# A change to a kernel

A Trainium2 kernel in raw Bass. Each change is traced through the code before it is run; then its result is given, and at the end why.

## The inputs

From the reference program:

~~~python
kernel_name = 'mk_conv_preact_d4_conv_nchw96_45f794'
~~~

The reference program's inputs, by name, type and shape:

~~~text
x: float32 [2, 96, 48, 48]
L0_conv_in_proj_w: float32 [384, 96]
L0_conv_conv_w: float32 [192, 1, 3, 3]
L0_conv_conv_b: float32 [192]
L0_conv_x_proj_w: float32 [4, 38, 192]
L0_conv_dt_proj_w: float32 [4, 192, 6]
L0_conv_dt_proj_b: float32 [4, 192]
L0_conv_A_log: float32 [4, 192, 16]
L0_conv_Ds: float32 [4, 192]
L0_conv_ln_g: float32 [192]
L0_conv_ln_b: float32 [192]
L0_conv_c1_w: float32 [384, 192, 1, 1]
L0_conv_c1_b: float32 [384]
L0_conv_bn1_g: float32 [384]
L0_conv_bn1_b: float32 [384]
L0_conv_bn1_m: float32 [384]
L0_conv_bn1_v: float32 [384]
L0_conv_c2_w: float32 [384, 1, 3, 3]
L0_conv_c2_b: float32 [384]
L0_conv_bn2_g: float32 [384]
L0_conv_bn2_b: float32 [384]
L0_conv_bn2_m: float32 [384]
L0_conv_bn2_v: float32 [384]
L0_conv_c3_w: float32 [96, 384, 1, 1]
L0_conv_c3_b: float32 [96]
L0_conv_se1_w: float32 [48, 96]
L0_conv_se1_b: float32 [48]
L0_conv_se2_w: float32 [96, 48]
L0_conv_se2_b: float32 [96]
L1_conv_weight: float32 [96, 96, 96]
L1_conv_bias: float32 [96]
L1_conv_mask: float32 [96, 96, 96]
L2_conv_diff_metric: float32 [96, 2, 2]
L3_conv_conv0_w: float32 [32, 32, 3, 3]
L3_conv_conv0_b: float32 [32]
L3_conv_conv05_w: float32 [64, 64, 1, 1]
L3_conv_conv05_b: float32 [64]
L3_conv_conv1_w: float32 [64, 64, 1, 1]
L3_conv_conv1_b: float32 [64]
L3_conv_conv2_w: float32 [96, 96, 3, 3]
L3_conv_conv2_b: float32 [96]
L3_conv_alpha_w1: float32 [8, 32]
L3_conv_alpha_b1: float32 [8]
L3_conv_alpha_w2: float32 [1, 8]
L3_conv_alpha_b2: float32 [1]
L3_conv_gfreq_w1: float32 [8, 32]
L3_conv_gfreq_b1: float32 [8]
L3_conv_gfreq_w2: float32 [128, 8]
L3_conv_gfreq_b2: float32 [128]
L3_conv_gsp_w1: float32 [8, 32]
L3_conv_gsp_b1: float32 [8]
L3_conv_gsp_w2: float32 [64, 8]
L3_conv_gsp_b2: float32 [64]
L3_conv_gfft_w1: float32 [8, 32]
L3_conv_gfft_b1: float32 [8]
L3_conv_gfft_w2: float32 [128, 8]
L3_conv_gfft_b2: float32 [128]
~~~

## The kernel

This version passes the check below. Parts that the changes do not touch are left out, as marked.

~~~python
from contextlib import ExitStack
import math
import numpy as np
import concourse.bass as bass
from concourse import mybir
F32 = mybir.dt.float32
BF16 = mybir.dt.bfloat16
I32 = mybir.dt.int32
ALU = mybir.AluOpType
ACT = mybir.ActivationFunctionType
AX = mybir.AxisListType
B, C, H, W = 2, 96, 48, 48
L = H * W
E = 2 * C
T = B * E // 128
R, N = 6, 16
K = 4
CH = 8 * W
NC = L // CH
BANK = 512
SEG = 2 * CH
NSEG = L // SEG
PW = W + 2
LOG_FLOOR = math.log(1e12)
C1 = C + 1
PAIR_ROWS = (C // 2 + 1) * C
PT = -(-PAIR_ROWS // 128)
# ... lines 28 to 30 left out
UH = W // 2 + 1
class Steps:
    def __init__(self, eng, sem):
        self.eng, self.sem, self.n = eng, sem, 0
# ... lines 35 to 38 left out
def space(nc, ctx, tag):
    numbers = []
    def sb(name, shape, dt=F32):
        return ctx.enter_context(nc.sbuf_tensor(f"{tag}_{name}", shape, dt))
    def sem(name):
        s = ctx.enter_context(nc.semaphore(f"{tag}_{name}"))
        numbers.append(s.num)
        return s
# ... lines 47 to 57 left out
def by_image(ap):
    return ap.rearrange("p (h w) -> p h w", w=W)
def interior(pad, border=1):
    return pad[:, border:border + H, border:border + W]
def scan_order(ap, k):
    v = ap[:, ::-1] if k % 2 else ap
    return v.rearrange("p (w h) -> p h w", h=H) if k >= 2 else v.rearrange("p (h w) -> p h w", w=W)
def banks(ps, first, count):
    return ps[:, first * BANK:(first + count) * BANK].rearrange("p (c n) -> p c n", n=BANK)[:, :, 0:CH]
# ... lines 67 to 70 left out
def group_norm(nc, tag, X, ps, gavg, st, outs, eps=1e-5):
    with ExitStack() as ctx:
        sb, sem = space(nc, ctx, tag)
# ... lines 74 to 78 left out
        block = ctx.enter_context(nc.Block())
# ... lines 80 to 106 left out
        def _(pe):
            pe.wait_ge(s_stat, B)
            pe.matmul(ps[0:C, 0:B], gavg[:, :], mv[:, :, 0], start=True, stop=True).then_inc(s_mean, 1)
            pe.wait_ge(s_spread, 1)
            pe.matmul(ps[0:C, BANK:BANK + B], gavg[:, :], sq[:, :], start=True, stop=True).then_inc(s_var, 1)
        @block.scalar
        def _(act):
            act.wait_ge(s_inv, 1)
            act.activation(rstd[:, :], t1[:, :], ACT.Sqrt).then_inc(s_root, 1)
def load(nc, tag, pairs):
    with ExitStack() as ctx:
        _, sem = space(nc, ctx, tag)
        s_in = sem("in")
        block = ctx.enter_context(nc.Block())
        @block.sync
        def _(sp):
            for dst, src in pairs:
                sp.dma_start(dst, src).then_inc(s_in, 16)
            sp.wait_ge(s_in, 16 * len(pairs))
def l0_project(nc, a, XG, ps, XI, Z, ahead):
    with ExitStack() as ctx:
        sb, sem = space(nc, ctx, "l0p")
# ... lines 129 to 134 left out
        s_in, s_pad, s_mm, s_ev, s_silu, s_tap, s_first, s_prod, s_sum = map(
            sem, "in pad mm ev silu tap first prod sum".split())
# ... lines 137 to 139 left out
        block = ctx.enter_context(nc.Block())
        parts = [[(0, 128, 0, 0)], [(0, 64, 128, 0), (64, 128, 0, 1)], [(0, 128, 64, 1)]]
        @block.sync
        def _(sp):
            sp.dma_start(w_in[:, :], a["w_in"]).then_inc(s_in, 16)
            sp.dma_start(cw[:, :, :], a["cw"]).then_inc(s_in, 16)
            sp.dma_start(cb[:, :], a["cb"]).then_inc(s_in, 16)
            for dst, src in ahead:
                sp.dma_start(dst, src).then_inc(s_ahead, 16)
            sp.wait_ge(s_in, 48)
            sp.wait_ge(s_ahead, 16 * len(ahead))
        @block.tensor
        def _(pe):
            pe.wait_ge(s_in, 48)
            for j in range(2 * T):
                half, t = divmod(j, T)
                for c in range(NC):
                    q = j * NC + c
                    if q >= 8:
                        pe.wait_ge(s_ev, q - 7)
                    for lo, hi, w0, b in parts[t]:
                        mm = pe.matmul(ps[lo:hi, (q % 8) * BANK:(q % 8) * BANK + CH],
                                       w_in[:, half * E + w0:half * E + w0 + hi - lo],
                                       XG[:, b, c * CH:(c + 1) * CH], start=True, stop=True)
                    mm.then_inc(s_mm, 1)
        @block.scalar
        def _(act):
            act.wait_ge(s_pad, T)
            act.wait_ge(s_in, 48)
            for j in range(2 * T):
                half, t = divmod(j, T)
                for c in range(NC):
                    q = j * NC + c
                    act.wait_ge(s_mm, q + 1)
                    src = ps[:, (q % 8) * BANK:(q % 8) * BANK + CH]
                    if half:
                        act.copy(Z[:, t, c * CH:(c + 1) * CH], src).then_inc(s_ev, 1)
                    else:
                        act.copy(pad[:, t, 1 + 8 * c:9 + 8 * c, 1:1 + W],
                                 src.rearrange("p (h w) -> p h w", w=W)).then_inc(s_ev, 1)
                if not half:
                    act.wait_ge(s_ev, NC * (j + 1))
                    for i in range(SUMS[t] + 1):
# ... lines 183 to 186 left out
                        dst = prod[:, g % 2, :] if i else acc[:, t, :]
                        act.activation(by_image(dst), pad[:, t, dy:dy + H, dx:dx + W], ACT.Copy,
                                       scale=cw[:, t, i:i + 1]).then_inc(s_prod if i else s_first, 1)
            for t in range(T):
                act.wait_ge(s_tap, sum(own[:t + 1]))
                act.activation(XI[:, t, :], acc[:, t, :], ACT.Silu, bias=cb[:, t:t + 1]).then_inc(s_silu, 1)
            act.wait_ge(s_silu, T)
        @block.vector
        def _(dve):
# ... lines 196 to 198 left out
            for t in range(T):
# ... lines 200 to 202 left out
                dst = by_image(acc[:, t, :])
                for n, i in enumerate(range(SUMS[t] + 1, TAPS)):
                    dy, dx = divmod(i, 3)
                    if n:
                        dve.wait_ge(s_tap, sum(own[:t]) + n)
                    dve.scalar_tensor_tensor(dst, pad[:, t, dy:dy + H, dx:dx + W], cw[:, t, i:i + 1], dst,
                                             ALU.mult, ALU.add).then_inc(s_tap, 1)
        @block.gpsimd
        def _(pool):
            for t in range(T):
                for n in range(SUMS[t]):
                    g = sum(SUMS[:t]) + n
                    if not n:
                        pool.wait_ge(s_first, t + 1)
                    else:
# ... lines 218 to 417 stand in the diff
        NR, NHV, NHP, NCB = 6, 2, 4, 4
        AHEAD = 3
        dlt, v, S, y = (sb(n, [128, 2, SEG]) for n in ("dlt", "v", "S", "y"))
        Bp, Cp = (sb(n, [3 * B * N, 2, SEG], BF16) for n in ("Bp", "Cp"))
        sel = sb("sel", [3 * B * N, 2, N * 128], BF16)
        na = sb("na", [128, 2, 2 * N])
        r = sb("r", [128, NR, SEG])
        h = sb("h", [128, N, SEG])
        hcv = sb("hcv", [128, NHV, SEG])
        hcp = sb("hcp", [128, NHP, SEG])
        cb = sb("cb", [128, NCB, SEG])
        floor = sb("floor", [128, 1])
        s_in = [sem(f"in{i}") for i in range(2)]
# ... lines 431 to 433 left out
        s_scan, s_ub, s_hv, s_hp, s_y, s_evac = map(sem, ("scan", "ub", "hv", "hp", "y", "evac"))
        s_own, s_shared, s_tanh, s_w, s_b, s_c, s_S, s_init = map(
            sem, ("own", "shared", "tanh", "w", "b", "c", "S", "init"))
        PB, PC, PY = 0, SEG, 3 * BANK
        PDA = (5 * BANK, 8 * BANK - SEG)
        MID = SEG - BANK
        block = ctx.enter_context(nc.Block())
        U = T * K * NSEG
# ... lines 442 to 449 left out
        def place(u):
            t, k = divmod(u // NSEG, K)
            return t, k, u % NSEG * SEG
# ... lines 453 to 462 left out
        def _(sp):
            def loads(u):
                t, k, c0 = place(u)
# ... lines 466 to 470 left out
                sp.dma_start(dlt[:, i, :], d["dlt"][t * K + k, :, c0:c0 + SEG]).then_inc(s_in[i], 16)
                sp.dma_start(na[:, i, :], d["na"][t * K + k]).then_inc(s_in[i], 16)
                sp.dma_start(Bp[:, i, :], d["bc"][k, 0, :, c0:c0 + SEG]).then_inc(s_in[i], 16)
                sp.dma_start(v[:, i, :], d["v"][t * K + k, :, c0:c0 + SEG]).then_inc(s_in[i], 16)
                sp.dma_start(Cp[:, i, :], d["bc"][k, 1, :, c0:c0 + SEG]).then_inc(s_in[i], 16)
            loads(0)
            for j in range(J):
                u, n = divmod(j, N)
                if by_pool(j):
                    t, k, c0 = place(u)
# ... lines 481 to 489 left out
            for i in range(2):
                sp.wait_ge(s_in[i], 16 * NLOAD * U // 2)
# ... lines 492 to 495 left out
        def _(pe):
            def spread(rows, at, j, done):
                i, n = (j // N) % 2, j % N
                t = j // (N * NSEG * K)
                for lo, hi in pieces(at):
                    mm = pe.matmul(ps[:, lo:hi], sel[:, t % 2, n * 128:(n + 1) * 128], rows[:, i, lo - at:hi - at],
                                   start=True, stop=True)
                mm.then_inc(done, 1)
# ... lines 504 to 514 left out
            def c_rows(j):
                if j:
                    pe.wait_ge(s_hv, dve_steps(j))
                pe.wait_ge(s_ub, min(j + AHEAD + 1, J))
                spread(Cp, PC, j, s_c)
            def add_y(j):
# ... lines 521 to 529 left out
                for lo, hi in pieces(PY):
                    mm = pe.matmul(ps[:, lo:hi], ident[:, :], hc[:, lo - PY:hi - PY],
                                   start=(n == 0), stop=(n == N - 1))
                mm.then_inc(s_y, 1)
# ... lines 534 to 651 left out
        sb, sem = space(nc, ctx, "l0n")
# ... lines 653 to 661 left out
        s_in, s_dve, s_mean, s_yc, s_sq, s_var, s_eps, s_inv, s_root, s_rep, s_n, s_aff, s_add = map(
            sem, "in dve mean yc sq var eps inv root rep n aff add".split())
# ... lines 664 to 668 left out
        block = ctx.enter_context(nc.Block())
# ... lines 670 to 715 left out
        def _(act):
            for t in range(T):
                act.wait_ge(s_yc, NC * (t + 1))
                act.activation(sq[:, t, :], iv[:, t, :], ACT.Square).then_inc(s_sq, 1)
            act.wait_ge(s_in, 64)
            for c in range(NC):
                act.wait_ge(s_inv, c + 1)
                act.activation(root[:, c * CH:(c + 1) * CH], root[:, c * CH:(c + 1) * CH], ACT.Sqrt).then_inc(s_root, 1)
            for q in range(NC * T):
                c, t = divmod(q, T)
                act.wait_ge(s_n, q + 1)
                ch = yk[:, t, c * CH:(c + 1) * CH]
                act.activation(ch, ch, ACT.Identity, scale=gb[:, t, 0:1], bias=gb[:, t, 1:2]).then_inc(s_aff, 1)
# ... lines 729 to 782 left out
        sb, sem = space(nc, ctx, "l0f")
# ... lines 784 to 796 left out
        block = ctx.enter_context(nc.Block())
# ... lines 798 to 926 left out
        def _(pool):
            for j in range(B * OT):
                for n in range(SUMS[j]):
                    g = pool_before[j] + n
                    if not n:
                        pool.wait_ge(s_first, j + 1)
                    else:
                        pool.wait_ge(s_sum, g)
                    pool.wait_ge(s_prod, g + 1)
                    pool.tensor_tensor(acc[:, j % 3, :], acc[:, j % 3, :], prod[:, g % 2, :], ALU.add
                                       ).then_inc(s_sum, 1)
def l1_pairs(nc, a, ps, X, pad, d):
    with ExitStack() as ctx:
        sb, sem = space(nc, ctx, "l1")
        wa = sb("wa", [128, PT, C])
        bias = sb("bias", [C, 1])
        rows, p = sb("rows", [C, B, PW, W]), sb("p", [C, B, L])
        base = sb("base", [128, 3, L])
# ... lines 945 to 947 left out
        s_w, s_edge, s_sum, s_sump, s_p, s_prod, s_used, s_out = map(
            sem, "w edge sum sump p prod used out".split())
# ... lines 950 to 955 left out
        block = ctx.enter_context(nc.Block())
# ... lines 957 to 980 left out
        def _(pool):
            pool.wait_ge(s_edge, 1)
            box(Steps(pool, s_sump), pool, 1)
        @block.scalar
        def _(act):
            for b, s_box in enumerate((s_sum, s_sump)):
                act.wait_ge(s_box, 4)
                act.mul(p[:, b, :], p[:, b, :], 1.0 / 9.0).then_inc(s_p, 1)
                act.wait_ge(s_p, b + 1)
                for lo, n in ((0, C), (C, 1), (C1, C), (C1 + C, 1), (2 * C1, 128 + C - 2 * C1)):
                    act.dma_start(d["po"][b, lo:lo + n, :], p[0:n, b, :]).then_inc(s_po[b], 16)
            for b in range(B):
                act.wait_ge(s_po[b], 80)
# ... lines 994 to 1020 left out
        def _(pe):
            pe.wait_ge(s_w, 32)
            with pe.Fori(0, B) as b:
                pe.wait_ge(s_out, b + 1)
                for i in range(PT):
                    pe.wait_ge(s_prod, b * PT + i + 2)
                    for c in range(NC):
                        mm = pe.matmul(ps[0:C, c * BANK:c * BANK + CH], wa[0:height[i], i, :],
                                       prod[0:height[i], i % 3, c * CH:(c + 1) * CH],
                                       start=(i == 0), stop=(i == PT - 1))
                    mm.then_inc(s_used, 1)
# ... lines 1032 to 1039 left out
    al = 0.65
# ... lines 1041 to 1055 left out
        lo = g * C
# ... lines 1057 to 1062 left out
        sb, sem = space(nc, ctx, "l2")
# ... lines 1064 to 1069 left out
        rows = sb("rows", [128, DT, HH + 2 * RAD, DW])
# ... lines 1071 to 1073 left out
        s_in, s_edge, s_dve, s_r2, s_q, s_ex, s_root, s_kern, s_diag, s_tap, s_ptap, s_pe, s_sum, s_all, s_back = map(
            sem, "in edge dve r2 q ex root kern diag tap ptap pe sum all back".split())
        s_prod = sem("prod")
        s_rows = [sem(f"rows{i}") for i in range(DT)]
        block = ctx.enter_context(nc.Block())
# ... lines 1079 to 1081 left out
        def _(sp):
            sp.dma_start(yg[:, :, :], a["grid"]).then_inc(s_in, 16)
            sp.dma_start(dm[:, :, :], a["dm"]).then_inc(s_in, 16)
            for tl, p0, ch0, n, b, hf in pieces:
                sp.wait_ge(s_edge, b + 1)
                sp.dma_start(rows[p0:p0 + n, tl, :, :],
                             pad[ch0:ch0 + n, b, hf * HH:hf * HH + HH + 2 * RAD, :]).then_inc(s_rows[tl], 16)
            for tl, p0, ch0, n, b, hf in pieces:
                sp.wait_ge(s_all, tl + 1)
                sp.dma_start(back[ch0:ch0 + n, b, hf * HL:(hf + 1) * HL], acc[p0:p0 + n, tl, :]).then_inc(s_back, 16)
            sp.wait_ge(s_in, 32)
# ... lines 1093 to 1207 left out
O_SP, O_AL, O_FR, O_FF = 0, 2 * C3, 2 * C3 + 1, 2 * C3 + 1 + 4 * C3
GO = O_FF + 4 * C3
BC = B * C3
# ... lines 1211 to 1214 left out
        sb, sem = space(nc, ctx, "l3g")
# ... lines 1216 to 1218 left out
        one = sb("one", [1, C3])
# ... lines 1220 to 1226 left out
        al = sb("al", [BC, 1])
# ... lines 1228 to 1233 left out
        block = ctx.enter_context(nc.Block())
# ... lines 1235 to 1260 left out
        def _(pool):
            pool.memset(G0[:, :, :, :], 0.0).then_inc(s_zero, 1)
# ... lines 1263 to 1338 left out
        sb, sem = space(nc, ctx, "l3f")
# ... lines 1340 to 1349 left out
        s_in, s_one, s_mm, s_ev, s_z, s_m, s_dve, s_v, s_out = map(sem, "in one mm ev z m dve v out".split())
        s_mst = sem("mst")
        block = ctx.enter_context(nc.Block())
        @block.sync
        def _(sp):
            sp.dma_start(e11[:, :], a["e11"]).then_inc(s_in, 16)
            for i in range(2):
                sp.wait_ge(s_v, i + 1)
                sp.dma_start(d["V"][:, i, :, :], M[:, i, :, :]).then_inc(s_out, 16)
            sp.wait_ge(s_m, 1)
            sp.dma_start(d["M"].rearrange("p u i k -> p (u i k)"), Mz[:, :, :, :].rearrange("p u i k -> p (u i k)")
                         ).then_inc(s_mst, 16)
            sp.wait_ge(s_mst, 16)
            sp.wait_ge(s_in, 16)
            sp.wait_ge(s_out, 32)
# ... lines 1365 to 1459 left out
def l3_inverse(nc, a, ps, X, G0, w0g, d):
    with ExitStack() as ctx:
        sb, sem = space(nc, ctx, "l3i")
# ... lines 1463 to 1473 left out
        s_b0, s_in, s_V, s_edge, s_mm, s_ev, s_sum, s_root, s_fst, s_cf, s_pst, s_c2, s_x = map(
            sem, "b0 in V edge mm ev sum root fst cf pst c2 x".split())
        s_cp = [sem(f"cp{b}") for b in range(B)]
        NIN = 6
        block = ctx.enter_context(nc.Block())
# ... lines 1479 to 1516 left out
        def _(sp):
# ... lines 1518 to 1531 left out
            for b in range(B):
# ... lines 1533 to 1536 left out
                sp.dma_start(interior(cat[C3:2 * C3, b, :, :]),
                             d["o"][0, :, rows, :].rearrange("h c w -> c h w")).then_inc(s_cp[b], 16)
# ... lines 1539 to 1543 left out
        def _(pool):
            pool.memset(cat[:, :, :, :], 0.0).then_inc(s_edge, 1)
        @block.tensor
        def _(pe):
            def bank_free(q):
                if q >= 8 + n_act:
                    pe.wait_ge(s_x, q - 7 - n_act)
# ... lines 1551 to 1553 left out
            for i, job in enumerate(phases):
# ... lines 1555 to 1560 left out
                for mms, rows, _, _ in job:
                    bank_free(q)
                    for lhsT, rhs, at, n, start, stop in mms:
                        mm = pe.matmul(ps[0:rows, (q % 8) * BANK + at:(q % 8) * BANK + at + n], lhsT, rhs,
                                       start=start, stop=stop)
                    mm.then_inc(s_mm, 1)
                    q += 1
            pe.wait_ge(s_cf, 16 * B)
            for b in range(B):
                pe.wait_ge(s_cp[b], 16)
                for c in range(NC):
                    bank_free(q)
                    for i in range(TAPS):
                        dy, dx = divmod(i, 3)
                        mm = pe.matmul(ps[0:C, (q % 8) * BANK:(q % 8) * BANK + CH], w2[:, i, :],
                                       cat[:, b, dy + 8 * c:dy + 8 * c + 8, dx:dx + W], start=(i == 0),
                                       stop=(i == TAPS - 1))
                    mm.then_inc(s_c2, 1)
                    q += 1
        @block.scalar
        def _(act):
            def root(b):
                rows = slice(C3 * b, C3 * b + C3)
                act.wait_ge(s_sum, b + 1)
                act.activation(P2[:, rows, :], P2[:, rows, :], ACT.Sqrt, scale=1.0 / (H * W)).then_inc(s_root, 1)
# ... lines 1586 to 1588 left out
            for job in phases:
                for mms, rows, dst, fn in job:
                    act.wait_ge(s_mm, q + 1)
                    n = mms[-1][2] + mms[-1][3]
                    src = ps[0:rows, (q % 8) * BANK:(q % 8) * BANK + n]
# ... lines 1594 to 1596 left out
                    else:
                        act.activation(dst, src, fn).then_inc(s_ev, 1)
# ... lines 1599 to 1603 left out
        def _(dve):
            for b in range(B):
                rows = slice(C3 * b, C3 * b + C3)
                dve.wait_ge(s_ev, squares[b])
                dve.tensor_tensor(P2[:, rows, :], O[:, rows, 0, :], O[:, rows, 1, :], ALU.add).then_inc(s_sum, 1)
            dve.wait_ge(s_in, 16 * NIN)
            for q in range(B * NC):
                b, c = divmod(q, NC)
                dve.wait_ge(s_c2, q + 1)
                xs = X[:, b, c * CH:(c + 1) * CH]
                o = ((n_act + q) % 8) * BANK
                dve.scalar_tensor_tensor(xs, ps[0:C, o:o + CH], b2[:, :], xs, ALU.add, ALU.add).then_inc(s_x, 1)
def l3(nc, a, ps, X, gavg, st):
    d = {"g": nc.dram_tensor("g3", (2 * C3, B, L), F32).ap(), "V": nc.dram_tensor("V", (BC, 2, H, H), F32).ap(),
         "M": nc.dram_tensor("M", (BC, H, 2, UH), F32).ap(), "o": nc.dram_tensor("o3", (2, H, BC, W), F32).ap()}
    with ExitStack() as ctx:
        sb, _ = space(nc, ctx, "l3")
        w0g = sb("w0g", [3 * C3, B, 3, C3])
        G0 = sb("G0", [3 * C3, B, PW, W])
        with ExitStack() as spectral:
            sb1, _ = space(nc, spectral, "l3w")
# ... lines 1625 to 1638 left out
def program(nc, a, x, out, layers=(0, 1, 2, 3)):
    with ExitStack() as ctx:
        sb, _ = space(nc, ctx, "net")
        ps = ctx.enter_context(nc.psum_tensor("ps", [128, 8 * BANK], F32))
        X = sb("X", [C, B, L])
# ... lines 1644 to 1648 left out
        pairs = nc.dram_tensor("pairs", (128, PT, C), F32).ap()
        if 0 in layers:
            d = {"dlt": nc.dram_tensor("dlt", (K * T, 128, L), F32).ap(),
                 "v": nc.dram_tensor("v", (K * T, 128, L), F32).ap(),
                 "y": nc.dram_tensor("y", (K * T, 128, L), F32).ap(),
                 "na": nc.dram_tensor("na", (K * T, 128, 2 * N), F32).ap(),
                 "cf": nc.dram_tensor("cf", (K, 2 * T, N, L), F32).ap(),
                 "pairs": pairs, "bc": nc.dram_tensor("bc", (K, 2, 3 * B * N, L), BF16).ap()}
            with ExitStack() as l0:
                sb0, _ = space(nc, l0, "l0")
                Z = sb0("Z", [128, T, L])
# ... lines 1660 to 1673 stand in the diff
                l0_norm(nc, a, ps, Z, Y, d, [(whole(w[n]), a[n]) for n in w])
                l0_ffn(nc, ps, X, Y, Z, w)
        if 1 in layers:
            with ExitStack() as l1:
                pad = space(nc, l1, "l1g")[0]("pad", [C, B, PW, PW])
                group_norm(nc, "gn1", X, ps, gavg, st, [interior(pad[:, b, :, :]) for b in range(B)])
                d = {"pairs": pairs, "po": nc.dram_tensor("po", (B, 128 + C, L), F32).ap()}
                l1_pairs(nc, a, ps, X, pad, d)
        if 2 in layers:
            with ExitStack() as l2:
                pad = space(nc, l2, "l2g")[0]("pad", [C, B, DW, DW])
# ... lines 1685 to 1689 left out
def row_tiles(x):
    x = np.concatenate([x] * B, axis=0)
    return np.ascontiguousarray(np.moveaxis(x.reshape(T, 128, *x.shape[1:]), 0, 1))
def layout(v):
    f = np.float32
    a = {}
    c = np.arange(C)
    a["gavg"] = ((c[:, None] // 3 == c[None, :] // 3) / 3).astype(f)
    a["ident"] = np.eye(128, dtype=f)
    p = "L0_conv_"
    a["w_in"] = np.ascontiguousarray(v[p + "in_proj_w"].T)
    a["cw"] = row_tiles(v[p + "conv_w"].reshape(E, TAPS))
    a["cb"] = row_tiles(v[p + "conv_b"])
# ... lines 1703 to 1724 stand in the diff
        for b in range(B):
            for n in range(N):
                sel[t, :, b, n, n, image[t] == b] = 1
    a["sel"] = sel.reshape(T, 3 * B * N, N * 128).astype(mybir.dt.np(BF16))
    a["Ds"] = row_tiles(np.ascontiguousarray(v[p + "Ds"].T))
    a["gb"] = row_tiles(np.stack([v[p + "ln_g"], v[p + "ln_b"]], 1))
    avg = np.zeros((128, 7, 128), f)
    for i, (src, dst) in enumerate(((0, 0), (1, 0), (0, 1), (1, 1), (2, 1), (1, 2), (2, 2))):
        avg[:, i] = (image[src][:, None] == image[dst][None, :]) / E
    a["avg"] = avg
# ... lines 1735 to 1742 left out
                                                "c2_b", "bn2_g", "bn2_b", "bn2_m", "bn2_v")], 1))
    a["c3b"] = v[p + "c3_b"].reshape(C, 1)
    a["se1"] = np.ascontiguousarray(v[p + "se1_w"].T)
    a["se2"] = np.ascontiguousarray(v[p + "se2_w"].T)
    seb = np.zeros((C, 2), f)
    seb[0:C // 2, 0], seb[:, 1] = v[p + "se1_b"], v[p + "se2_b"]
    a["seb"] = seb
    i = np.arange(PT * 128)
    ci, cj = i % C, i % C1
    keep = (i < PAIR_ROWS) & (cj < C)
# ... lines 1753 to 1760 stand in the diff
    a["grid"] = np.ascontiguousarray(np.broadcast_to(yy.astype(f), (128, 2, KS * KS)))
    a["dm"] = np.moveaxis(np.tile(v["L2_conv_diff_metric"].reshape(C, 4), (2 * B, 1)).reshape(DT, 128, 4), 0, 1)
    layout3(v, a)
    return {k: np.ascontiguousarray(x) for k, x in a.items()}
def transform_basis(n):
    s = np.zeros(n)
    s[1] = s[n - 1] = 1.0
    idx = (np.arange(n)[:, None] - np.arange(n)[None, :]) % n
    S = s[idx] + np.diag(np.fft.fft(s).real)
    r, even = n // 2, 1 - n % 2
    P = np.zeros((n, n))
    P[0, 0] = 1.0
    for i in range(1, r - even + 1):
        P[i, i] = P[i, n - i] = 1 / math.sqrt(2)
    if even:
        P[r, r] = 1.0
    for i in range(r + 1, n):
        P[i, i], P[i, n - i] = -1 / math.sqrt(2), 1 / math.sqrt(2)
    CS = P @ S @ P.T
    h = n // 2 + 1
    ec, vc = np.linalg.eigh(CS[:h, :h])
    es, vs = np.linalg.eigh(CS[h:, h:])
# ... lines 1783 to 1788 left out
def layout3(v, a):
# ... lines 1790 to 1793 left out
    for i, (name, c0, o, n) in enumerate((("gsp", 0, O_SP, 2 * C3), ("alpha", C3, O_AL, 1),
                                          ("gfreq", C3, O_FR, 4 * C3), ("gfft", 2 * C3, O_FF, 4 * C3))):
# ... lines 1796 to 1818 left out
    full, half = 2 * np.pi * np.outer(i, i) / H, 2 * np.pi * np.outer(i, k) / W
# ... lines 1820 to 1843 left out
~~~

## The check

Each version is built for the chip and then run in the instruction-level simulator with its race detector on. The run must end, and the outputs must be finite and agree with the reference within bounds. A version can fail by a data race, a semaphore race, a deadlock, NaN or inf, wrong values, a read of memory that it has not written, or a refusal by the build. The simulator fills memory that was never written with NaN and refuses most reads of bytes that still belong to an earlier tile.

## Change 1, to the kernel above

~~~diff
--- before.py
+++ after.py
@@ -218,200 +218,274 @@
                         pool.wait_ge(s_sum, g)
                     pool.wait_ge(s_prod, g + 1)
                     pool.tensor_tensor(acc[:, t, :], acc[:, t, :], prod[:, g % 2, :], ALU.add).then_inc(s_sum, 1)
-def l0_rows(nc, a, ps, XI, P, d, w_bc, w_dt, al):
+def l0_steps(nc, a, ps, XI, Z, d, w_bc, w_dt, w_up, al):
     with ExitStack() as ctx:
-        sb, sem = space(nc, ctx, "l0r")
+        sb, sem = space(nc, ctx, "l0s")
+        NE, NW, ND, NPC = 3, 2, 3, 8
+        UN = L // SEG
+        U = K * T * UN
+        one = sb("one", [128, 1])
         na = sb("na", [128, K * T, 2 * N])
+        P = sb("P", [128, L])
         bc = sb("bc", [128, 2, L])
-        rest = sb("rest", [128, L])
-        parts = sb("parts", [128, 2, 3, L], BF16)
-        wa, wb, mask = (sb(n, [128, PT, C]) for n in ("wa", "wb", "mask"))
-        s_wa, s_wb, s_ma, s_mb, s_pair, s_wout = map(sem, "wa wb ma mb pair wout".split())
-        s_bc, s_bce, s_hi, s_mid, s_lo, s_rest, s_na, s_out = map(
-            sem, "bc bce hi mid lo rest na out".split())
+        rest, XT = sb("rest", [128, L]), sb("XT", [128, L])
+        parts = sb("parts", [128, 3, L], BF16)
+        e, wm = sb("e", [128, NE, SEG]), sb("wm", [128, NW, SEG])
+        dl, vv = sb("dl", [128, ND, SEG]), sb("vv", [128, ND, SEG])
+        wa, wb, ma, mb = (sb(n, [128, NPC, C]) for n in ("wa", "wb", "ma", "mb"))
+        s_in, s_na, s_dt, s_pa, s_pd, s_bc, s_bce, s_hi, s_mid, s_lo, s_rest, s_xt = map(
+            sem, "in na dt pa pd bc bce hi mid lo rest xt".split())
+        s_x, s_ab, s_e, s_ln, s_wm, s_q, s_a, s_dl, s_vv = map(sem, "x ab e ln wm q a dl vv".split())
+        s_out, s_pin, s_pair, s_pout = map(sem, "out pin pair pout".split())
+        s_dst = [sem(f"dst{i}") for i in range(ND)]
+        s_vst = [sem(f"vst{i}") for i in range(ND)]
+        s_part = [sem(f"part{i}") for i in range(3)]
         block = ctx.enter_context(nc.Block())
+        CUT = [(o, min(o + NPC, PT)) for o in range(0, PT, NPC)]
+        def pairs_done(n):
+            return 3 * n
+        SLOT3 = 8
+        def slot(i):
+            return i % 2 if i < SLOT3 else (i - SLOT3 + 2) % 3
+        def base(i):
+            return (0, 2, 6)[slot(i)] * BANK
+        def before(i):
+            return max((j for j in range(i) if slot(j) == slot(i)), default=None)
+        def place(i):
+            g = i // UN
+            return g, g // K, g % K, i % UN * SEG
+        LN = 4 * BANK
         @block.sync
         def _(sp):
-            for dst, src, s_done in ((wa, "wa", s_wa), (mask, "ma", s_ma), (wb, "wb", s_wb)):
-                sp.dma_start(dst[:, :, :], a[src]).then_inc(s_done, 16)
-            sp.wait_ge(s_na, 2)
-            sp.dma_start(d["na"].rearrange("g p n -> p g n"), na[:, :, :]).then_inc(s_out, 16)
-            sp.wait_ge(s_pair, 1)
-            sp.dma_start(mask[:, :, :], a["mb"]).then_inc(s_mb, 16)
-            for m in range(2):
+            sp.dma_start(one[:, :], a["one"]).then_inc(s_in, 16)
+            def pair_loads(n):
+                lo, hi = CUT[n]
+                if n:
+                    sp.wait_ge(s_pout, 16 * n)
+                for dst, src in ((wa, "wa"), (ma, "ma"), (wb, "wb"), (mb, "mb")):
+                    sp.dma_start(dst[:, 0:hi - lo, :], a[src][:, lo:hi, :]).then_inc(s_pin, 16)
+            def pair_store(n):
+                lo, hi = CUT[n]
+                sp.wait_ge(s_pair, pairs_done(n + 1))
+                sp.dma_start(d["pairs"][:, lo:hi, :], wa[:, 0:hi - lo, :]).then_inc(s_pout, 16)
+            def c_rows(m):
                 sp.wait_ge(s_bce, NC * (m + 1))
                 for r in range(4):
                     k, b = 2 * m + r // 2, r % 2
                     lo = 64 * (r // 2) + 32 + N * b
                     sp.dma_start(d["cf"][k, 3 * b:3 * b + 3, :, :].rearrange("r n l -> n r l"),
                                  bc[lo:lo + N, m, :].unsqueeze(1).to_broadcast([N, 3, L])).then_inc(s_out, 16)
-                for i, s_part in enumerate((s_hi, s_mid, s_lo)):
-                    sp.wait_ge(s_part, m + 1)
-                    for r in range(4):
-                        k, s = 2 * m + r // 2, r % 2
-                        sp.dma_start(d["bc"][k, s, i * B * N:(i + 1) * B * N, :],
-                                     parts[32 * r:32 * r + 32, m, i, :]).then_inc(s_out, 16)
-            sp.wait_ge(s_pair, 4)
-            sp.dma_start(d["pairs"], wa[:, :, :]).then_inc(s_wout, 16)
-            sp.wait_ge(s_out, 16 * 33)
-            sp.wait_ge(s_wout, 16)
-        @block.gpsimd
-        def _(pool):
-            pool.wait_ge(s_wa, 16)
-            pool.wait_ge(s_ma, 16)
-            pool.tensor_tensor(wa[:, :, :], wa[:, :, :], mask[:, :, :], ALU.mult).then_inc(s_pair, 1)
-            pool.wait_ge(s_wb, 16)
-            pool.wait_ge(s_mb, 16)
-            pool.tensor_tensor(wb[:, :, :], wb[:, :, :], mask[:, :, :], ALU.mult).then_inc(s_pair, 1)
-            pool.wait_ge(s_pair, 2)
-            pool.tensor_tensor(wa[:, 1:, :], wa[:, 1:, :], wb[:, 1:, :], ALU.add).then_inc(s_pair, 1)
-            pool.wait_ge(s_pair, 3)
-            pool.tensor_tensor(wa[C:128, 0, :], wa[C:128, 0, :], wb[C:128, 0, :], ALU.add).then_inc(s_pair, 1)
+            def part_rows(m, i):
+                sp.wait_ge((s_hi, s_mid, s_lo)[i], m + 1)
+                for r in range(4):
+                    k, s = 2 * m + r // 2, r % 2
+                    sp.dma_start(d["bc"][k, s, i * B * N:(i + 1) * B * N, :],
+                                 parts[32 * r:32 * r + 32, i, :]).then_inc(s_part[i], 16)
+            pair_loads(0)
+            sp.wait_ge(s_na, 2)
+            sp.dma_start(d["na"].rearrange("g p n -> p g n"), na[:, :, :]).then_inc(s_out, 16)
+            for i in range(U):
+                g, t, k, c0 = place(i)
+                sp.wait_ge(s_dl, i + 1)
+                sp.dma_start(d["dlt"][g, :, c0:c0 + SEG], dl[:, i % ND, :]).then_inc(s_dst[i % ND], 16)
+                sp.wait_ge(s_vv, i + 1)
+                sp.dma_start(d["v"][g, :, c0:c0 + SEG], vv[:, i % ND, :]).then_inc(s_vst[i % ND], 16)
+                if i == 4:
+                    c_rows(0)
+                if i == 8:
+                    c_rows(1)
+                for m in range(2):
+                    for n in range(3):
+                        if i == (5, 7, 9)[n] + 5 * m:
+                            part_rows(m, n)
+                if i >= 18 and (i - 18) % 4 == 0 and (i - 18) // 4 < len(CUT):
+                    n = (i - 18) // 4
+                    pair_store(n)
+                    if n + 1 < len(CUT):
+                        pair_loads(n + 1)
+            for i in range(ND):
+                sp.wait_ge(s_dst[i], 16 * (U // ND))
+                sp.wait_ge(s_vst[i], 16 * (U // ND))
+            for i in range(3):
+                sp.wait_ge(s_part[i], 16 * 8)
+            sp.wait_ge(s_out, 16 * 9)
+            sp.wait_ge(s_pout, 16 * len(CUT))
         @block.tensor
         def _(pe):
-            for q in range(3 * NC):
+            for c in range(NC):
+                for t in range(T):
+                    mm = pe.matmul(ps[:, c * BANK:c * BANK + CH], w_dt[:, t, :], XI[:, t, c * CH:(c + 1) * CH],
+                                   start=(t == 0), stop=(t == T - 1))
+                mm.then_inc(s_dt, 1)
+            def bc_chunk(q):
                 m, c = divmod(q, NC)
-                if q >= 8:
-                    pe.wait_ge(s_bce, q - 7)
-                o = (q % 8) * BANK
+                if q >= 2:
+                    pe.wait_ge(s_bce, q - 1)
+                o = (6 + q % 2) * BANK
                 for t in range(T):
-                    w = w_bc[:, m, t, :] if m < 2 else w_dt[:, t, :]
-                    mm = pe.matmul(ps[0:128 if m < 2 else K * B * R, o:o + CH], w, XI[:, t, c * CH:(c + 1) * CH],
+                    mm = pe.matmul(ps[:, o:o + CH], w_bc[:, m, t, :], XI[:, t, c * CH:(c + 1) * CH],
                                    start=(t == 0), stop=(t == T - 1))
                 mm.then_inc(s_bc, 1)
-        @block.scalar
-        def _(act):
-            act.mul(na[:, :, 0:N], al[:, :, :], -1.0).then_inc(s_na, 1)
-            act.mul(na[:, :, N:2 * N], al[:, :, :], -0.5).then_inc(s_na, 1)
-            for m in range(2):
-                for c in range(NC):
-                    q = m * NC + c
-                    act.wait_ge(s_bc, q + 1)
-                    for r in range(2):
-                        ins = act.copy(scan_order(bc[:, m, :], 2 * m + r)[64 * r:64 * r + 64, 8 * c:8 * c + 8, :],
-                                       ps[64 * r:64 * r + 64, (q % 8) * BANK:(q % 8) * BANK + CH]
-                                       .rearrange("p (h w) -> p h w", w=W))
-                    ins.then_inc(s_bce, 1)
-                act.wait_ge(s_bce, NC * (m + 1))
-                act.copy(parts[:, m, 0, :], bc[:, m, :]).then_inc(s_hi, 1)
-                act.wait_ge(s_rest, m + 1)
-                act.copy(parts[:, m, 1, :], rest[:, :]).then_inc(s_mid, 1)
-            for c in range(NC):
-                q = 2 * NC + c
-                act.wait_ge(s_bc, q + 1)
-                act.copy(P[:, c * CH:(c + 1) * CH], ps[0:K * B * R, (q % 8) * BANK:(q % 8) * BANK + CH]
-                         ).then_inc(s_bce, 1)
-        @block.vector
-        def _(dve):
-            for m in range(2):
-                dve.wait_ge(s_hi, m + 1)
-                if m:
-                    dve.wait_ge(s_lo, m)
-                dve.tensor_tensor(rest[:, :], bc[:, m, :], parts[:, m, 0, :], ALU.subtract).then_inc(s_rest, 1)
-                dve.wait_ge(s_mid, m + 1)
-                dve.wait_ge(s_rest, m + 1)
-                dve.tensor_tensor(parts[:, m, 2, :], rest[:, :], parts[:, m, 1, :], ALU.subtract).then_inc(s_lo, 1)
-def l0_steps(nc, ps, XI, P, d, w_up, dtb):
-    with ExitStack() as ctx:
-        sb, sem = space(nc, ctx, "l0s")
-        NS = 4
-        HI = L // 2
-        x0, e, ln, wm = (sb(n, [128, NS, HI]) for n in ("x0", "e", "ln", "wm"))
-        dl, vv = (sb(n, [128, 2, L]) for n in ("dl", "vv"))
-        s_up, s_x0, s_ab, s_e, s_ln, s_wm, s_c, s_sumv, s_sump, s_min, s_dl, s_vv = map(
-            sem, "up x0 ab e ln wm c sumv sump min dl vv".split())
-        s_store = [sem(f"store{i}") for i in range(2)]
-        G = K * T
-        Q = 2 * G
-        by_dve = lambda q: q % 4 == 3
-        block = ctx.enter_context(nc.Block())
-        def rows(tile, q):
-            g, half = q // 2, q % 2
-            return scan_order(tile[:, g % 2, :], g % K)[:, half * (H // 2):(half + 1) * (H // 2), :]
-        @block.sync
-        def _(sp):
-            for g in range(G):
-                sp.wait_ge(s_dl, 2 * g + 2)
-                sp.dma_start(d["dlt"][g], dl[:, g % 2, :]).then_inc(s_store[g % 2], 16)
-                sp.wait_ge(s_vv, 2 * g + 2)
-                sp.dma_start(d["v"][g], vv[:, g % 2, :]).then_inc(s_store[g % 2], 16)
-            for i in range(2):
-                sp.wait_ge(s_store[i], 32 * (G // 2))
-        @block.tensor
-        def _(pe):
-            for q in range(Q):
-                g, half = q // 2, q % 2
-                if q >= 2:
-                    pe.wait_ge(s_ab, q - 1)
-                for c in range(3 * half, 3 * half + 3):
-                    mm = pe.matmul(ps[:, c * BANK:c * BANK + CH], w_up[:, g, :],
-                                   P[:, c * CH:(c + 1) * CH], start=True, stop=True)
-                mm.then_inc(s_up, 1)
+            def x_unit(i):
+                g, _, _, c0 = place(i)
+                if before(i) is None:
+                    if slot(i) < 2:
+                        pe.wait_ge(s_pa, NC)
+                        pe.wait_ge(s_pd, NC)
+                    else:
+                        pe.wait_ge(s_bce, 2 * NC)
+                else:
+                    pe.wait_ge(s_dl, before(i) + 1)
+                o = base(i)
+                for lo, hi in ((0, BANK), (BANK, SEG)):
+                    mm = pe.matmul(ps[:, o + lo:o + hi], w_up[:, g, :], P[:, c0 + lo:c0 + hi], start=True, stop=True)
+                mm.then_inc(s_x, 1)
+            bc_chunk(0)
+            bc_chunk(1)
+            x_unit(0)
+            x_unit(1)
+            for i in range(2, U):
+                x_unit(i)
+                for q in range(2 * (i - 1), 2 * i):
+                    if q < 2 * NC:
+                        bc_chunk(q)
         @block.scalar
         def _(act):
             act.preload_act_table_set("natural_log_exp_and_others")
-            for i in range(Q + 1):
-                q = i
-                if q < Q:
-                    g, half, s = q // 2, q % 2, q % NS
-                    b = dtb[:, g // K, g % K:g % K + 1]
-                    act.wait_ge(s_up, q + 1)
-                    if q >= NS:
-                        act.wait_ge(s_dl, q - NS + 1)
-                    act.activation(x0[:, s, :].rearrange("p (c n) -> p c n", n=CH), banks(ps, 3 * half, 3),
-                                   ACT.Identity, bias=b).then_inc(s_x0, 1)
-                    act.activation(e[:, s, :].rearrange("p (c n) -> p c n", n=CH), banks(ps, 3 * half, 3),
-                                   ACT.Abs, bias=b).then_inc(s_ab, 1)
-                q = i - 1
-                if 0 <= q < Q:
-                    act.wait_ge(s_ab, q + 1)
-                    act.activation(e[:, q % NS, :], e[:, q % NS, :], ACT.Exp, scale=-1.0).then_inc(s_e, 1)
-                    act.wait_ge(s_e, q + 1)
-                    act.activation(ln[:, q % NS, :], e[:, q % NS, :], ACT.Ln, bias=1.0).then_inc(s_ln, 1)
+            act.wait_ge(s_in, 16)
+            for c in range(NC):
+                act.wait_ge(s_dt, c + 1)
+                for k in range(2):
+                    rows = slice(32 * k, 32 * k + 32)
+                    ins = act.activation(scan_order(P, k)[rows, 8 * c:8 * c + 8, :],
+                                         ps[rows, c * BANK:c * BANK + CH].rearrange("p (h w) -> p h w", w=W),
+                                         ACT.Identity, bias=one[rows, :])
+                ins.then_inc(s_pa, 1)
+            def evacuate(q):
+                m, c = divmod(q, NC)
+                act.wait_ge(s_bc, q + 1)
+                for r in range(2):
+                    ins = act.copy(scan_order(bc[:, m, :], 2 * m + r)[64 * r:64 * r + 64, 8 * c:8 * c + 8, :],
+                                   ps[64 * r:64 * r + 64, (6 + q % 2) * BANK:(6 + q % 2) * BANK + CH]
+                                   .rearrange("p (h w) -> p h w", w=W))
+                ins.then_inc(s_bce, 1)
+            def cast_hi(m):
+                act.wait_ge(s_bce, NC * (m + 1))
+                if m:
+                    act.wait_ge(s_part[0], 16 * 4)
+                    act.wait_ge(s_rest, 1)
+                act.copy(parts[:, 0, :], bc[:, m, :]).then_inc(s_hi, 1)
+            def cast_mid(m):
+                act.wait_ge(s_rest, m + 1)
+                if m:
+                    act.wait_ge(s_part[1], 16 * 4)
+                    act.wait_ge(s_lo, 1)
+                act.copy(parts[:, 1, :], rest[:, :]).then_inc(s_mid, 1)
+            for i in range(U + 1):
+                if i < U:
+                    act.wait_ge(s_x, i + 1)
+                    if i >= NE:
+                        act.wait_ge(s_dl, i - NE + 1)
+                    act.activation(e[:, i % NE, :], ps[:, base(i):base(i) + SEG], ACT.Abs).then_inc(s_ab, 1)
+                if i:
+                    act.wait_ge(s_e, i)
+                    if i >= 2:
+                        act.wait_ge(s_a, i - 1)
+                    act.activation(ps[:, LN:LN + SEG], e[:, (i - 1) % NE, :], ACT.Ln, bias=1.0).then_inc(s_ln, 1)
+                if i < U:
+                    act.wait_ge(s_ab, i + 1)
+                    act.activation(e[:, i % NE, :], e[:, i % NE, :], ACT.Exp, scale=-1.0).then_inc(s_e, 1)
+                if i == 0:
+                    act.mul(na[:, :, 0:N], al[:, :, :], -1.0).then_inc(s_na, 1)
+                    act.mul(na[:, :, N:2 * N], al[:, :, :], -0.5).then_inc(s_na, 1)
+                for q in range(2 * (i - 1), 2 * i):
+                    if 0 <= q < 2 * NC:
+                        evacuate(q)
+                for m in range(2):
+                    if i == 3 + 5 * m:
+                        cast_hi(m)
+                    if i == 6 + 5 * m:
+                        cast_mid(m)
         @block.vector
         def _(dve):
-            n_own = 0
-            for i in range(Q + 2):
-                q = i
-                if q < Q:
-                    dve.wait_ge(s_e, q + 1)
-                    dve.tensor_scalar(wm[:, q % NS, :], e[:, q % NS, :], 1.0, -1.0, ALU.add, ALU.add).then_inc(s_wm, 1)
-                q = i - 1
-                if 0 <= q < Q:
-                    s = q % NS
-                    if by_dve(q):
-                        dve.wait_ge(s_c, q + 1)
-                        dve.wait_ge(s_ln, q + 1)
-                        dve.tensor_tensor(ln[:, s, :], ln[:, s, :], wm[:, s, :], ALU.add).then_inc(s_sumv, 1)
-                        n_own += 1
-                        dve.wait_ge(s_sumv, n_own)
-                    else:
-                        dve.wait_ge(s_sump, q + 1 - n_own)
-                    dve.tensor_tensor(ln[:, s, :], ln[:, s, :], e[:, s, :], ALU.min).then_inc(s_min, 1)
-                q = i - 2
-                if q >= 0:
-                    dve.wait_ge(s_dl, q + 1)
-                    half = q % 2
-                    dve.tensor_tensor(rows(vv, q), by_image(XI[:, q // 2 // K, half * HI:(half + 1) * HI]),
-                                      rows(dl, q), ALU.mult).then_inc(s_vv, 1)
-                q = i - 1
-                if 0 <= q < Q:
-                    s = q % NS
-                    dve.wait_ge(s_min, q + 1)
-                    if q >= 4:
-                        dve.wait_ge(s_store[q // 2 % 2], 32 * (q // 4))
-                    dve.scalar_tensor_tensor(rows(dl, q), by_image(x0[:, s, :]), 0.0, by_image(ln[:, s, :]),
-                                             ALU.max, ALU.add).then_inc(s_dl, 1)
+            dve.wait_ge(s_in, 16)
+            for c in range(NC):
+                dve.wait_ge(s_dt, c + 1)
+                for k in range(2, K):
+                    rows = slice(32 * k, 32 * k + 32)
+                    ins = dve.tensor_scalar(scan_order(P, k)[rows, 8 * c:8 * c + 8, :],
+                                            ps[rows, c * BANK:c * BANK + CH].rearrange("p (h w) -> p h w", w=W),
+                                            one[rows, :], None, ALU.add)
+                ins.then_inc(s_pd, 1)
+            ln = ps[:, LN:LN + SEG]
+            def rounded(i):
+                dve.wait_ge(s_e, i + 1)
+                dve.tensor_scalar(wm[:, i % NW, :], e[:, i % NE, :], 1.0, -1.0, ALU.add, ALU.add).then_inc(s_wm, 1)
+            rounded(0)
+            for i in range(U):
+                dve.wait_ge(s_ln, i + 1)
+                dve.wait_ge(s_wm, i + 1)
+                dve.tensor_tensor(ln, wm[:, i % NW, :], ln, ALU.subtract).then_inc(s_q, 1)
+                if i + 1 < U:
+                    rounded(i + 1)
+                dve.wait_ge(s_q, i + 1)
+                es = e[:, i % NE, :]
+                dve.scalar_tensor_tensor(es, ln, 0.0, es, ALU.max, ALU.subtract).then_inc(s_a, 1)
+                dve.wait_ge(s_a, i + 1)
+                if i >= ND:
+                    dve.wait_ge(s_vv, i - ND + 1)
+                    dve.wait_ge(s_dst[i % ND], 16 * (i // ND))
+                dve.scalar_tensor_tensor(dl[:, i % ND, :], ps[:, base(i):base(i) + SEG], 0.0, es, ALU.max, ALU.subtract
+                                         ).then_inc(s_dl, 1)
         @block.gpsimd
         def _(pool):
-            for q in range(Q):
-                s = q % NS
-                pool.wait_ge(s_wm, q + 1)
-                pool.tensor_tensor(wm[:, s, :], e[:, s, :], wm[:, s, :], ALU.subtract).then_inc(s_c, 1)
-                if not by_dve(q):
-                    pool.wait_ge(s_c, q + 1)
-                    pool.wait_ge(s_ln, q + 1)
-                    pool.tensor_tensor(ln[:, s, :], ln[:, s, :], wm[:, s, :], ALU.add).then_inc(s_sump, 1)
+            def remainder(m):
+                pool.wait_ge(s_hi, m + 1)
+                if m:
+                    pool.wait_ge(s_lo, m)
+                pool.tensor_tensor(rest[:, :], bc[:, m, :], parts[:, 0, :], ALU.subtract).then_inc(s_rest, 1)
+            def last_part(m):
+                pool.wait_ge(s_mid, m + 1)
+                pool.wait_ge(s_rest, m + 1)
+                if m:
+                    pool.wait_ge(s_part[2], 16 * 4)
+                pool.tensor_tensor(parts[:, 2, :], rest[:, :], parts[:, 1, :], ALU.subtract).then_inc(s_lo, 1)
+            def turned(t):
+                if t:
+                    pool.wait_ge(s_vv, t * K * UN)
+                pool.tensor_copy(XT[:, :].rearrange("p (w h) -> p h w", h=H), by_image(XI[:, t, :])).then_inc(s_xt, 1)
+            def pair_op(n, step):
+                lo, hi = CUT[n]
+                w = hi - lo
+                if step == 0:
+                    pool.wait_ge(s_pin, 64 * (n + 1))
+                    pool.tensor_tensor(wa[:, 0:w, :], wa[:, 0:w, :], ma[:, 0:w, :], ALU.mult).then_inc(s_pair, 1)
+                if step == 1:
+                    pool.tensor_tensor(wb[:, 0:w, :], wb[:, 0:w, :], mb[:, 0:w, :], ALU.mult).then_inc(s_pair, 1)
+                if step == 2:
+                    pool.wait_ge(s_pair, pairs_done(n) + 2)
+                    pool.tensor_tensor(wa[:, 0:w, :], wa[:, 0:w, :], wb[:, 0:w, :], ALU.add).then_inc(s_pair, 1)
+            for i in range(U):
+                g, t, k, c0 = place(i)
+                if i == 4:
+                    turned(0)
+                if i in (2 * K * UN - 10, 3 * K * UN - 10):
+                    turned(t)
+                src = XT[:, :] if k >= 2 else XI[:, t, :]
+                src = src[:, ::-1] if k % 2 else src
+                if k >= 2:
+                    pool.wait_ge(s_xt, t + 1)
+                pool.wait_ge(s_dl, i + 1)
+                if i >= ND:
+                    pool.wait_ge(s_vst[i % ND], 16 * (i // ND))
+                pool.tensor_tensor(vv[:, i % ND, :], src[:, c0:c0 + SEG], dl[:, i % ND, :], ALU.mult).then_inc(s_vv, 1)
+                for m in range(2):
+                    if i == 2 + 5 * m:
+                        remainder(m)
+                    if i == 5 + 5 * m:
+                        last_part(m)
+                if i >= 15 and (i - 15) % 4 < 3 and (i - 15) // 4 < len(CUT):
+                    pair_op((i - 15) // 4, (i - 15) % 4)
 def l0_scan(nc, a, ps, ident, d):
     with ExitStack() as ctx:
         sb, sem = space(nc, ctx, "l0c")
@@ -1660,14 +1734,12 @@
                 with ExitStack() as early:
                     sb1, _ = space(nc, early, "l0e")
                     XI = sb1("XI", [128, T, L])
-                    w = {n: sb1(n, a[n].shape) for n in ("w_bc", "w_dt", "A", "w_up", "dtb")}
+                    w = {n: sb1(n, a[n].shape) for n in ("w_bc", "w_dt", "A", "w_up")}
                     with ExitStack() as first:
                         XG = space(nc, first, "l0x")[0]("XG", [C, B, L])
                         group_norm(nc, "gn0", X, ps, gavg, st, [by_image(XG[:, b, :]) for b in range(B)])
                         l0_project(nc, a, XG, ps, XI, Z, [(whole(w[n]), a[n]) for n in w])
-                    P = sb1("P", [K * B * R, L])
-                    l0_rows(nc, a, ps, XI, P, d, w["w_bc"], w["w_dt"], w["A"])
-                    l0_steps(nc, ps, XI, P, d, w["w_up"], w["dtb"])
+                    l0_steps(nc, a, ps, XI, Z, d, w["w_bc"], w["w_dt"], w["w_up"], w["A"])
                 l0_scan(nc, a, ps, ident, d)
                 Y = sb0("Y", [128, T, L])
                 w = {n: sb0(n, a[n].shape) for n in ("c1", "c3", "ffn", "c2", "c3b", "se1", "se2", "seb")}
@@ -1703,22 +1775,27 @@
     image = (np.arange(B * E) // E).reshape(T, 128)
     xp, dp = v[p + "x_proj_w"], v[p + "dt_proj_w"]
     w_bc = np.zeros((128, 2, T, 128), f)
-    w_dt = np.zeros((128, T, K, B, R), f)
-    w_up = np.zeros((K, B, R, T, K, 128), f)
+    w_dt = np.zeros((128, T, K, 32), f)
+    w_up = np.zeros((K, 32, T, K, 128), f)
+    one = np.zeros((K, 32, 1), f)
+    one[:, B * R] = 1
+    a["one"] = one.reshape(128, 1)
     xe = row_tiles(np.ascontiguousarray(np.transpose(xp, (2, 0, 1))))
     de = row_tiles(np.ascontiguousarray(np.transpose(dp, (1, 0, 2))))
+    db = row_tiles(np.ascontiguousarray(v[p + "dt_proj_b"].T))
     for t in range(T):
+        for k in range(K):
+            w_up[k, B * R, t, k] = db[:, t, k]
         for b in range(B):
             rows = image[t] == b
             for k in range(K):
-                w_dt[rows, t, k, b] = xe[rows, t, k, 0:R]
-                w_up[k, b][:, t, k, rows] = de[rows, t, k].T
+                w_dt[rows, t, k, R * b:R * b + R] = xe[rows, t, k, 0:R]
+                w_up[k, R * b:R * b + R][:, t, k, rows] = de[rows, t, k].T
                 for s in range(2):
                     o = 64 * (k % 2) + 32 * s + N * b
                     w_bc[rows, k // 2, t, o:o + N] = xe[rows, t, k, R + N * s:R + N * (s + 1)]
-    a["w_bc"], a["w_dt"] = w_bc, w_dt.reshape(128, T, K * B * R)
-    a["w_up"] = w_up.reshape(K * B * R, T * K, 128)
-    a["dtb"] = row_tiles(np.ascontiguousarray(v[p + "dt_proj_b"].T))
+    a["w_bc"], a["w_dt"] = w_bc, w_dt.reshape(128, T, 128)
+    a["w_up"] = w_up.reshape(128, T * K, 128)
     a["A"] = row_tiles(np.ascontiguousarray(np.transpose(v[p + "A_log"], (1, 0, 2)))).reshape(128, T * K, N)
     sel = np.zeros((T, 3, B, N, N, 128), f)
     for t in range(T):
@@ -1753,8 +1830,8 @@
     cj = cj % C
     for name, key in (("w", "weight"), ("m", "mask")):
         src = v["L1_conv_" + key]
-        for n, (p0, p1) in (("a", (ci, cj)), ("b", (cj, ci))):
-            g = np.where(keep[:, None], src[:, p0, p1].T, f(0))
+        for n, (p0, p1), some in (("a", (ci, cj), keep), ("b", (cj, ci), keep & (i >= C))):
+            g = np.where(some[:, None], src[:, p0, p1].T, f(0))
             a[name + n] = np.ascontiguousarray(np.moveaxis(g.reshape(PT, 128, C), 0, 1))
     a["l1b"] = v["L1_conv_bias"].reshape(C, 1)
     yy = np.stack(np.divmod(np.arange(KS * KS), KS)) - RAD
~~~

### Trace

1. The hunks, in order.
   - `l0_rows` is removed and its work is folded into `l0_steps`. New tiles: `one`, `P` [128, L], `bc`, `rest`, `XT`, `parts` (one generation), `e` x3, `wm` x2, `dl`/`vv` x3, and pair buffers of 8 tiles.
   - PSUM: dt chunks use banks 0-5, x units banks 0-1, 2-3 and later 6-7, the log banks 4-5, bc chunks banks 6 and 7. All five queues are rewritten.
   - `program`: `dtb` and the old `P` are dropped, leaving one call.
   - `layout`: `w_dt` and `w_up` are padded to 32 rows per direction, `one` is added, and the bias sits in row `B * R` of `w_up`.
   - The pair layout zeroes `wb` and `mb` for i < C.

2. Constants: L=2304, CH=384, NC=6, SEG=768, T=3, UN=3, U=36, PT=37. `CUT` has five pieces, the last of width 5.

3. Layout. Does the bias arrive? `w_dt` column 32k+12 is zero, so PSUM holds 0 there and `bias=one[rows, :]` (or the Vector add) makes it 1. `w_up[k, B * R, t, k] = db[:, t, k]` multiplies it. Rows 13-31 are 0 against 0. Rows 6b..6b+5 match between `w_dt` and `w_up`. Other directions' rows of `P` meet zero weights for g. The reshape gives `T * K` in the order t*K+k, which is g.

4. Scan order. `scan_order(P, k)` stores each 32-row block in its own order, so x comes out in scan order. For v, k=1 reads `XI` reversed. `XT` holds (w h) order for k=2 and is reversed for k=3. These agree. `scan_order(P, 0)` calls `rearrange` on the tensor itself rather than on a slice; nothing printed shows it refused, so a small build risk stays.

5. Arithmetic. q = wm - ln; a = max(q,0) - e; dl = max(x,0) - a = max(x,0) + min(e, ln + e - wm). That is the old formula. `wm[:, i % NW, :], ln` has a single PSUM input, as does each `scalar_tensor_tensor`, so the Trainium skill's limit of one PSUM tensor input per Vector instruction holds. Pool touches only SBUF.

6. dt phase. Scalar reads partitions 0-63 and Vector 64-127 of the same bank c. Is this a collision? The Trainium skill's PSUM page measures different quadrants of one bank as clean. PE writes bank c+1, and each dt bank is written only once. `x_unit(0)` waits `s_pa` and `s_pd` at 6, which covers both halves of `P` and banks 0-3. Banks 4-5 are next written by Ln(0), after `s_e` 1, after `s_x` 1, after both counts. Closed.

7. x slots. Units 0-7 alternate 0,1; unit 8 takes slot 2, 9 takes 0, 10 takes 1, 11 takes 2. `before(2)`=0 waits `s_dl` 1, `before(9)`=6 waits 7, `before(11)`=8 waits 9. dl(j) follows Ln(j) and so Abs(j), hence one wait covers both readers. Unit 8 waits `s_bce` 12, when banks 6-7 are fully evacuated. Adjacent units never share a slot, so Abs(i+1) and dl(i) use different banks.

8. bc chunks. Chunk q waits `s_bce` q-1, i.e. evacuation q-2 of the same bank. PE issues 2,3 after x_unit(2), up to 10,11 after x_unit(6); Scalar evacuates 0,1 at i=1 up to 10,11 at i=6. The last chunk, 11, needs `s_bce` 10, given by i=5. No cycle.

9. e, wm and log. Abs(3) waits `s_dl` 1, freeing e slot 0. Ln(i-1) waits `s_a` i-1, so a(i-2) has left banks 4-5. `dve.wait_ge(s_q, i + 1)` and `dve.wait_ge(s_a, i + 1)` cover the same-engine reads. The Trainium skill's Vector page says such reads need the semaphore, and it is there. wm slot (i+1)%2 was last read by q(i-1), already waited for through `s_q`.

10. Is there a cycle, with Vector at i waiting for Exp(i+1) before a(i)? Exp(i+1) needs x_unit(i+1), which in two-slot mode needs `s_dl` i, i.e. dl(i-1), already issued. Ln(i) needs a(i-1), also done. Exp does not need a(i). Closed for i=0, 5 and 34; at 35 there is no `rounded`.

11. Splits and Pool.
    - Remainder(0), after vv(2), waits `s_hi` 1 from Scalar i=3, which needs dl(1) and a(1). That is available.
    - Last_part(0), after vv(5), waits `s_mid` 1 from i=6, which needs dl(4), which needs only vv(1).
    - Remainder(1), after vv(7), waits `s_hi` 2 from i=8. That cast needs `s_part[0]` 64, from SP i=5 with `s_vv` 6.
    - Last_part(1), after vv(10), waits `s_mid` 2 from i=11. vv(10) needs Ln(10), which Scalar issues before that cast. The cast needs `s_part[1]` 64 from SP i=7 with `s_vv` 8. `s_part[2]` 64 comes from SP i=9 with `s_vv` 10.
    
    All resolve.

12. Reuse of the single `parts` and `rest`. Part 0 is overwritten after its four stores and `s_rest` 1, part 1 after `s_part[1]` and `s_lo` 1, part 2 after `s_part[2]`. Remainder(1) waits `s_lo` 1, which follows `s_mid` 1, so Scalar's read of `rest` is finished too. The second round of stores is gated by counts of 2, raised only after the 64-waits, so no early completion can fill them.

13. dl and vv rings. dl(9) waits `s_vv` 7 (vv(6) read the slot) and `s_dst[0]` 48 (stores 0, 3, 6). vv(9) waits `s_vst[0]` 48. Store i follows dl(i), so the waits are not ambiguous. Final counts: 12 stores per slot, 192; `s_part` 8 stores, 128; `s_out` 1+8=9. All match.

14. `XT`. turned(0) at i=4 precedes first use at 6. turned(1) at i=14 waits `s_vv` 12, the last t=0 unit being 11; first use is 18. turned(2) at 26 waits 24; first use is 30. Readers wait `s_xt` t+1.

15. Pairs. Pool handles n=0 at 15-17 and n=4 at 31-33. SP stores at 18, 22, 26, 30, 34. Loads for n=1 are issued at SP 18 after `s_pout` 16; Pool 19 waits `s_pin` 128; SP 18 needs only vv(18). Step 2 waits 3n+2. Was the old skip of rows below C lost? The added term is now zero for i < C, exactly the rows formerly left out. Closed.

16. Space: the new block holds about 107.5 KB per partition, with X, Z, XI and weights about 85 KB, near 193 KB against about 213 KB. The removed `l0_steps` was larger. There are 34 semaphores in this block.

17. Start. SP issues `one` first, then waits `s_na` 2, which Scalar raises at i=0 after Exp(0), needing only `one` from SP. No cycle.

18. Weighing: no fault found. The riskiest new access is the overwriting of the single `parts[:, 0, :]` at i=8, closed by `act.wait_ge(s_part[0], 16 * 4)` and `act.wait_ge(s_rest, 1)`. What remains is the `rearrange` on the bare `P` and the simulator's view of two engines in different quadrants of one bank. The forecast is a pass.

Verdict before the run: it passes the check (chance of passing: 84 in 100).

### Result

The version passed the check. It also gave the right result on a Trainium2 chip.

## Why change 1 passed

A near version failed with a data race:

~~~text
RaceCondition: Serialization hazard (Pool instruction with Q7 core 6 reading SBUF partitions 96-111 then Pool instruction with Q7 core 0 reading SBUF partitions 96-111): the earlier instruction is Pool instruction #36 and engine Pool is only synchronized with Pool instructions through #35 when the current instruction issues; two Q7 cores both reading, or both writing, the same 16 SBUF partitions at the same time can corrupt data and hang the Pool engine (seen on trn2 hardware). Make the Pool engine wait for the earlier instruction's completion before it issues the current one.
Earlier instruction:
[cut]
~~~

From that version to this one:

~~~diff
--- before.py
+++ after.py
@@ -244,5 +244,5 @@
         CUT = [(o, min(o + NPC, PT)) for o in range(0, PT, NPC)]
         def pairs_done(n):
-            return 3 * n + (1 if n else 0)
+            return 3 * n
         SLOT3 = 8
         def slot(i):
@@ -465,9 +465,5 @@
                 if step == 2:
                     pool.wait_ge(s_pair, pairs_done(n) + 2)
-                    if n == 0:
-                        pool.tensor_tensor(wa[C:128, 0, :], wa[C:128, 0, :], wb[C:128, 0, :], ALU.add
-                                           ).then_inc(s_pair, 1)
-                    f = 1 if n == 0 else 0
-                    pool.tensor_tensor(wa[:, f:w, :], wa[:, f:w, :], wb[:, f:w, :], ALU.add).then_inc(s_pair, 1)
+                    pool.tensor_tensor(wa[:, 0:w, :], wa[:, 0:w, :], wb[:, 0:w, :], ALU.add).then_inc(s_pair, 1)
             for i in range(U):
                 g, t, k, c0 = place(i)
@@ -1835,6 +1831,6 @@
     for name, key in (("w", "weight"), ("m", "mask")):
         src = v["L1_conv_" + key]
-        for n, (p0, p1) in (("a", (ci, cj)), ("b", (cj, ci))):
-            g = np.where(keep[:, None], src[:, p0, p1].T, f(0))
+        for n, (p0, p1), some in (("a", (ci, cj), keep), ("b", (cj, ci), keep & (i >= C))):
+            g = np.where(some[:, None], src[:, p0, p1].T, f(0))
             a[name + n] = np.ascontiguousarray(np.moveaxis(g.reshape(PT, 128, C), 0, 1))
     a["l1b"] = v["L1_conv_bias"].reshape(C, 1)
~~~

The easiest place to break was the pair sum on Pool. The near version added the tail of tile 0 with `wa[C:128, 0, :]`, where C = 96. In a Pool compute instruction the Q7 cores count from the operand's start partition, so core 0 of that add takes partitions 96-111. In a full-width instruction core 6 takes them.

The add ran at i = 17, right after the full-width multiply into `vv`. Its wait, `pool.wait_ge(s_pair, pairs_done(n) + 2)`, gives `s_pair` 2, which covers Pool's instructions only up to the second mask multiply, not the multiply into `vv` after it. The message fits: Pool was synchronised through #35, likely the `wb` mask multiply, and #36 is likely the multiply into `vv`.

The rule is in the message: two cores must not read, or write, the same 16 partitions at once. It matches the Trainium skill's GPSIMD page, where consecutive Pool instructions are no barrier between cores.

The present version adds `wa[:, 0:w, :]` from partition 0. Every Pool instruction in `l0_steps` then starts at partition 0 across 128 partitions, so each core keeps its own 16. The mask `keep & (i >= C)` zeroes the `b` weights below row C, which keeps the values right. The old `l0_rows` had the same `C:128` add, protected by `pool.wait_ge(s_pair, 3)` on the Pool instruction just before it.

The trace in hindsight. The pass was reached without naming the Q7 core hazard. Step 15 came nearest: it judged the full-width add and the zeroed rows for values only, and step 5 checked Pool only for its memory.

Step 15, "SP 18 needs only vv(18)", is false: `pair_store(0)` also waits `s_pair` 3, raised by Pool at i = 17, and the s_dl wait needs 19. Step 11, "which needs only vv(1)", is false: dl(4) also waits `s_dst[1]` 16, the store of unit 1. None of these waits closes a cycle.

The result settles the doubt about `rearrange` on the bare `P` and, with the chip run, gives no sign of trouble from two engines in different quadrants of one bank.

To carry over. When Pool work is moved between other Pool instructions, compare the start partitions of neighbouring operands. If they differ so that two Q7 cores meet the same 16 partitions, check for a wait on the immediately preceding instruction, not just on the data's producer.
